# A change to a kernel

A Trainium2 kernel in raw Bass for eight cores. Each change is traced through the code before it is run; then its result is given, and at the end why.

## The inputs

From the reference program:

~~~python
kernel_name = 'mk_prb_d1_jaxref_1024_94cc3e'
def setup_inputs(seed: int = 0):
    np.random.seed(seed)
    _w = jnp.asarray
    def _L0_attn_setup():
        import jax, jax.numpy as jnp
        import numpy as np
        D_MODEL = 1024
        OMEGA_DIM = 64
        VQ_CODES = 256
        VQ_DIM = 64
        N_PARAMS = OMEGA_DIM * (OMEGA_DIM - 1) // 2
        TRIU_R, TRIU_C = np.triu_indices(OMEGA_DIM, k=1)
        RMS_EPS = 1e-06
        NORM_EPS = 1e-12
        def _normalize(v):
            n = jnp.linalg.norm(v, axis=-1, keepdims=True)
            return v / jnp.maximum(n, NORM_EPS)
        def _rmsnorm(x, w):
            ms = jnp.mean(x * x, axis=-1, keepdims=True)
            return x * jax.lax.rsqrt(ms + RMS_EPS) * w
        key = jax.random.key(seed)
        ks = jax.random.split(key, 12)
        B, L = (16, 4096)
        s = 0.02
        return {'x': jax.random.normal(ks[0], (B, L, D_MODEL), jnp.float32), 'omega_proj_w': jax.random.normal(ks[1], (N_PARAMS, D_MODEL), jnp.float32) * s, 'omega_proj_b': jnp.zeros((N_PARAMS,), jnp.float32), 'omega_out_w': jax.random.normal(ks[2], (D_MODEL, OMEGA_DIM), jnp.float32) * s, 'omega_out_b': jnp.zeros((D_MODEL,), jnp.float32), 'vq_proj_in_w': jax.random.normal(ks[3], (VQ_DIM, D_MODEL), jnp.float32) * s, 'vq_proj_in_b': jnp.zeros((VQ_DIM,), jnp.float32), 'vq_proj_out_w': jax.random.normal(ks[4], (D_MODEL, VQ_DIM), jnp.float32) * s, 'vq_proj_out_b': jnp.zeros((D_MODEL,), jnp.float32), 'codebook': jax.random.normal(ks[5], (VQ_CODES, VQ_DIM), jnp.float32), 'omega_mix': jnp.float32(0.1), 'vq_mix': jnp.float32(0.05), 'norm_w': jnp.ones((D_MODEL,), jnp.float32)}
    _L0_attn_in = _L0_attn_setup()
    def _L0_ffn_setup():
        import jax, jax.numpy as jnp
        import numpy as np
        def _binarize(w):
            alpha = jax.lax.stop_gradient(jnp.mean(jnp.abs(w), axis=1, keepdims=True))
            bw = alpha * jnp.sign(w)
            return w + jax.lax.stop_gradient(bw - w)
        key = jax.random.key(seed)
        k1, k2, k3, k4, k5 = jax.random.split(key, 5)
        D, H = (1024, 4096)
        x = jax.random.normal(k1, (64, 196, D), dtype=jnp.float32)
        w1 = jax.random.normal(k2, (H, D), dtype=jnp.float32) * 0.02
        b1 = jax.random.normal(k3, (H,), dtype=jnp.float32) * 0.02
        w2 = jax.random.normal(k4, (D, H), dtype=jnp.float32) * 0.02
        b2 = jax.random.normal(k5, (D,), dtype=jnp.float32) * 0.02
        return {'x': x, 'w1': w1, 'b1': b1, 'w2': w2, 'b2': b2}
    _L0_ffn_in = _L0_ffn_setup()
    _d = {
        "L0_attn_x": _L0_attn_in["x"],
        "L0_attn_omega_proj_w": _L0_attn_in["omega_proj_w"],
        "L0_attn_omega_proj_b": _L0_attn_in["omega_proj_b"],
        "L0_attn_omega_out_w": _L0_attn_in["omega_out_w"],
        "L0_attn_omega_out_b": _L0_attn_in["omega_out_b"],
        "L0_attn_vq_proj_in_w": _L0_attn_in["vq_proj_in_w"],
        "L0_attn_vq_proj_in_b": _L0_attn_in["vq_proj_in_b"],
        "L0_attn_vq_proj_out_w": _L0_attn_in["vq_proj_out_w"],
        "L0_attn_vq_proj_out_b": _L0_attn_in["vq_proj_out_b"],
        "L0_attn_codebook": _L0_attn_in["codebook"],
        "L0_attn_omega_mix": _L0_attn_in["omega_mix"],
        "L0_attn_vq_mix": _L0_attn_in["vq_mix"],
        "L0_attn_norm_w": _L0_attn_in["norm_w"],
        "L0_ffn_w1": _L0_ffn_in["w1"],
        "L0_ffn_b1": _L0_ffn_in["b1"],
        "L0_ffn_w2": _L0_ffn_in["w2"],
        "L0_ffn_b2": _L0_ffn_in["b2"],
    }
    _x0 = _d["L0_attn_x"]
    _d["L0_attn_x"] = jax.random.normal(jax.random.fold_in(jax.random.key(seed), 1), (16, 4096, 1024), dtype=_x0.dtype)
    del _x0
    return _d
~~~

## The kernel

This version passes the check below. Parts that the changes do not touch are left out, as marked.

~~~python
import dataclasses
import numpy as np
import concourse.bass as bass
import concourse.mybir as mybir
from concourse.bass_utils import run_bass_kernel_spmd
from contextlib import ExitStack
F32 = mybir.dt.float32
BF16 = mybir.dt.bfloat16
FP8 = mybir.dt.float8e4
ALU = mybir.AluOpType
AF = mybir.ActivationFunctionType
AX = mybir.AxisListType
B, L, D, H = 16, 4096, 1024, 4096
NCORE = 8
NB = B // NCORE
TCORE = NB * L
NGRP = TCORE // 128
NTILE = TCORE // 512
OD, VQN, VQD = 64, 256, 64
LN_EPS = 1e-5
RMS_EPS = 1e-6
NDEF = 4
LAG = 14
NOP = 35
PREP_O = {1: (8, 16), 2: (28, 32), 3: (32, 40), 4: (43, 51), 5: (54, 62)}
PREP_H = {2: (16, 28), 4: (40, 43), 5: (51, 54), 6: (62, 64)}
MEAN_AT = {2: 5, 6: 1}
TTR_O = {(2, 6): (0, 3), (2, 7): (3, 6), (3, 0): (30, 33),
         (6, 2): (0, 3), (6, 3): (3, 6), (6, 4): (6, 9), (6, 5): (9, 12), (6, 6): (12, 15), (6, 7): (15, 18)}
TTR_H = {3: (6, 30), 7: (18, 33)}
CHAIN_AT = {3: 1, 7: 0}
ALPHA_AT = {0: 0, 4: 1, 8: 2, 12: 3, 16: 4, 19: 5, 22: 6, 25: 7}
XN_AT = {0: 0, 5: 1, 14: 2, 21: 3}
SQ_AT = {8: 0, 15: 1, 22: 2, 29: 3}
LIE_AT = {3: 0, 10: 1, 17: 2, 24: 3}
def bc(ap, parts, free):
    return dataclasses.replace(ap, ap=[[0, parts]] + list(free))
def ramp_h1():
    order = []
    for i in range(32 + LAG):
        if i < 32:
            order.append((0, i))
        if i >= LAG:
            order.append((1, i - LAG))
    return order
RAMP = ramp_h1()
def z_order():
    order = []
    for t in range(NDEF, NTILE):
        order += [(t, j) for j in range(4)]
        if 9 <= t < 9 + NDEF:
            order += [(t - 9, j) for j in range(4)]
    return order
ZN = {tj: n for n, tj in enumerate(z_order())}
def rc(g):
    return 8 * (g // 4) + g % 4
def nmc(g):
    return rc(g) + 4
def h1_seq(t, m):
    if t < 2:
        return RAMP.index((t, m))
    return 32 * t + m
def signs_by(i):
    if i < LAG:
        return i + 5
    return min(64, LAG + 5 + (7 * (i - LAG)) // 5)
def o2_bank(o):
    if o < 6:
        return (3, 4, 5, 6, 7, 2)[o]
    return 3 + o % 2
def build_program():
    nc = bass.Bass("TRN2", target_bir_lowering=False)
    def din(name, shape):
        return nc.dram_tensor(name, shape, F32, kind="ExternalInput").ap()
    x_h = din("x", [TCORE, D])
    out_h = nc.dram_tensor("out", [TCORE, D], F32, kind="ExternalOutput").ap()
    w1_h = din("w1t", [32, 128, D])
    w2_h = din("w2t", [32, 128, D])
    b1_h = din("b1c", [128, 32])
    b2_h = din("b2", [1, D])
    gam_h = din("gam", [1, D])
    opw_h = din("opwz", [32, 96, D])
    opb_h = din("opbz", [96, 32])
    vqw_h = din("vqw", [VQD, D])
    vqb_h = din("vqb", [VQD, 1])
    stack_h = din("owstack", [128, D])
    rows_h = din("obrows", [2, D])
    cbT_h = din("cbT", [VQD, VQN])
    cbz_h = din("cbz", [128, 2 * 128])
    mix_h = din("mix", [1, 2])
    eye_h = din("eyef", [128, 128])
    rev_h = din("rev", [1, VQN])
    ctx = ExitStack()
    def sb(name, shape, dtp):
        return ctx.enter_context(nc.sbuf_tensor(name, shape, dtp))
    s1T = sb("s1T", [128, 32 * D], FP8)
    s2T = sb("s2T", [128, 32 * D], FP8)
    g0 = sb("g0", [128, 32 * 512], BF16)
    g1 = sb("g1", [128, 32 * 512], BF16)
    xn_a = sb("xn_a", [128, 8 * 512], BF16)
    am_reg = sb("am_reg", [128, 8 * 512], BF16)
    xbr = sb("xbr", [128, 2 * D], F32)
    xnb = sb("xnb", [128, 2 * D], BF16)
    pring = sb("pring", [128, 3 * D], F32)
    wreg = sb("wreg", [128, 6 * D], F32)
    acc = sb("acc", [128, D], F32)
    xh = sb("xh", [65, 5 * 512], BF16)
    stt = sb("stt", [128, 2 * NGRP], F32)
    eyef = sb("eyef_s", [128, 128], F32)
    ones128 = sb("ones128", [128, 128], F32)
    alpha1 = sb("alpha1", [128, 32], F32)
    b1c = sb("b1c_s", [128, 32], F32)
    konst = sb("konst", [128, 4], F32)
    st6 = sb("st6", [128, 2 * 12], F32)
    mv = sb("mv", [128, 4 * 2], F32)
    ve = sb("ve", [128, 4], F32)
    ms = sb("ms", [128, 4], F32)
    ve2 = sb("ve2", [128, 4], F32)
    rstd2 = sb("rstd2", [128, 4], F32)
    nmrs = sb("nmrs", [128, 1], F32)
    mixr = sb("mixr", [128, 2], F32)
    cbz = sb("cbz_s", [128, 2 * 128], F32)
    cbT = sb("cbT_s", [64, VQN], F32)
    cbn = sb("cbn", [128, 2], F32)
    opb_s = sb("opb_s", [96, 32], F32)
    P = sb("P", [96, 32], F32)
    vqb_s = sb("vqb_s", [64, 1], F32)
    vqc = sb("vqc", [64, 1], F32)
    vqs = sb("vqs", [1, 1], F32)
    vqn = sb("vqn", [1, 1], F32)
    mx = sb("mx", [1, 1], F32)
    sc_c = sb("sc_c", [128, 2], F32)
    ohc = sb("ohc", [128, 2], F32)
    km1 = sb("km1", [128, 65], F32)
    km2 = sb("km2", [2, 65], F32)
    U = sb("U", [64, 64], F32)
    omg = sb("omg", [64, 64], F32)
    om2 = sb("om2", [64, 64], F32)
    gt = sb("gt", [64, 64], F32)
    def over(base, name, shape, dtp, off):
        return nc.alloc_sbuf_tensor_at(name, shape, dtp, offset=nc.lookup_mloc(base).addr + off)
    zbuf = over(g1, "zbuf", [128, 4 * D], F32, 0)
    preb = over(g1, "preb", [128, 2 * D], F32, 16384)
    tmp = over(g1, "tmp", [128, 2 * 512], F32, 24576)
    junk = over(g1, "junk", [128, D], BF16, 28672)
    rowS = over(g1, "rowS", [1, VQN], F32, 30720)
    rev = over(g1, "rev_s", [1, VQN], F32, 31744)
    xnb_x = over(g1, "xnb_x", [128, 2 * D], BF16, 24576)
    xn_b = over(am_reg, "xn_b", [128, 8 * 512], BF16, 0)
    alpha2 = over(am_reg, "alpha2", [128, D], F32, 0)
    Mb = [over(am_reg, f"Mb{b}", [65, D], BF16, 4096 + 2048 * b) for b in range(2)]
    gamma_rep = over(wreg, "gamma_rep", [128, D], F32, 8192)
    b2_rep = over(wreg, "b2_rep", [128, D], F32, 12288)
    wab = over(wreg, "wab", [128, 8 * 128], F32, 12288)
    KB = [ctx.enter_context(nc.psum_tensor(f"K{i}", [128, 512], F32)) for i in range(8)]
    def sem(name):
        return ctx.enter_context(nc.semaphore(name))
    ld_p = [sem(f"ld_p{i}") for i in range(3)]
    ld_w = [sem(f"ld_w{i}") for i in range(4)]
    ld_q = [sem(f"ld_q{i}") for i in range(5)]
    ld_xb = [sem(f"ld_xb{i}") for i in range(2)]
    ld_tr = [sem(f"ld_tr{i}") for i in range(4)]
    ld_z = [sem(f"ld_z{i}") for i in range(4)]
    ld_d = [sem(f"ld_d{i}") for i in range(3)]
    ld_op = [sem(f"ld_op{i}") for i in range(4)]
    ld_eye = sem("ld_eye"); ld_b1 = sem("ld_b1"); ld_gb = sem("ld_gb"); ld_small = sem("ld_small")
    ld_late = sem("ld_late")
    st = [sem(f"st{j}") for j in range(4)]
    st_d = [sem(f"st_d{i}") for i in range(3)]
    pe_h1 = sem("pe_h1"); pe_o2 = sem("pe_o2"); pe_al = sem("pe_al"); pe_a2 = sem("pe_a2")
    pe_lie = sem("pe_lie"); pe_g1 = sem("pe_g1"); pe_ch = sem("pe_ch"); pe_fin = sem("pe_fin")
    act_sgn = sem("act_sgn"); act_gelu = sem("act_gelu"); act_xh = sem("act_xh")
    act_xn = sem("act_xn"); act_sq = sem("act_sq"); act_xnb = sem("act_xnb")
    dve_init = sem("dve_init"); dve_red = sem("dve_red"); dve_al = sem("dve_al"); dve_mv = sem("dve_mv")
    dve_nmr = sem("dve_nmr"); dve_acc = sem("dve_acc"); dve_ev = sem("dve_ev")
    dve_y = sem("dve_y"); dve_pre = sem("dve_pre"); dve_z = sem("dve_z"); dve_hs = sem("dve_hs")
    dve_hm = sem("dve_hm"); dve_ttr = sem("dve_ttr"); dve_par = sem("dve_par"); dve_ch = sem("dve_ch")
    dve_mb = sem("dve_mb"); dve_cbn = sem("dve_cbn")
    pool_rs = sem("pool_rs"); pool_r2 = sem("pool_r2"); pool_cbn = sem("pool_cbn"); pool_vq = sem("pool_vq")
    def xn_of(t):
        return xn_b if t == 1 else xn_a
    def g_of(t):
        return g1 if t == 1 else g0
    def xh_of(t):
        s = t if t < NDEF else NDEF
        return xh[:, 512 * s: 512 * (s + 1)]
    def ystage(t, j):
        if t < 2:
            return wslot(j)
        return zbuf[:, D * j: D * (j + 1)]
    def xslot(t, j):
        if t < NDEF:
            e = (4 * t + j) % 3
            return pring[:, D * e: D * (e + 1)]
        return zbuf[:, D * j: D * (j + 1)]
    def wslot(i):
        r = (0, 1, 4, 5)[i % 4]
        return wreg[:, D * r: D * (r + 1)]
    def op_ring(e):
        return wslot(e)
    def pslot(g):
        if g == 3:
            return preb[:, 0:D]
        if 4 <= g < 8:
            return zbuf[:, D * (g - 4): D * (g - 3)]
        return pring[:, D * (g % 3): D * (g % 3 + 1)]
    def rowbuf(t, j):
        if t < 2 and j >= 2:
            return xnb_x[:, D * (j - 2): D * (j - 1)]
        return xnb[:, D * (j % 2): D * (j % 2 + 1)]
    def p_landed(g):
        if 3 <= g < 8:
            return ld_q[g - 3], 16
        return ld_p[g % 3], 16 if g < 3 else 16 * ((g - 8) // 3 + 2)
    def sync_prog(sy):
        def prep_load(g):
            if 8 <= g < 11:
                sy.wait_ge(dve_acc, 8)
            elif g >= 11:
                sy.wait_ge(dve_acc, g - 2)
            sy.dma_start(out=pslot(g), in_=x_h[128 * g: 128 * (g + 1), :]).then_inc(p_landed(g)[0], 16)
        issued = {"x": 8}
        def prep_upto(last):
            for g in range(issued["x"], min(last + 1, NGRP)):
                prep_load(g)
            issued["x"] = max(issued["x"], last + 1)
        def xb_load(t, j):
            if 4 * t + j >= 10:
                sy.wait_ge(act_xnb, 4 * t + j - 1)
            sy.dma_start(out=xbr[:, D * (j % 2): D * (j % 2 + 1)],
                         in_=x_h[512 * t + 128 * j: 512 * t + 128 * (j + 1), :]).then_inc(ld_xb[j % 2], 16)
        def w_load(i):
            if i >= 4:
                sy.wait_ge(act_sgn, i - 3)
                sy.wait_ge(dve_red, i - 3)
            src = w1_h[i, :, :] if i < 32 else w2_h[i - 32, :, :]
            sy.dma_start(out=wslot(i), in_=src).then_inc(ld_w[i % 4], 16)
        def z_load(t, j):
            sy.wait_ge(st[j], 16 * t)
            sy.dma_start(out=zbuf[:, D * j: D * (j + 1)],
                         in_=x_h[512 * t + 128 * j: 512 * t + 128 * (j + 1), :]).then_inc(ld_z[j], 16)
        def turn(t, j):
            sy.wait_ge(act_xnb, 4 * t + j + 1)
            if t >= 2:
                sy.wait_ge(pe_h1, 32 * t)
            sy.dma_start_transpose(out=xn_of(t)[:].rearrange("p (c q) -> p c q", c=8)[:, :, 128 * j: 128 * (j + 1)],
                                   in_=rowbuf(t, j)).then_inc(ld_tr[j], 16)
        def def_load(d, j):
            e = 4 * d + j
            if e >= 3:
                sy.wait_ge(st_d[e % 3], 16 * (e // 3))
            else:
                sy.wait_ge(dve_acc, NGRP)
            sy.dma_start(out=xslot(d, j),
                         in_=x_h[512 * d + 128 * j: 512 * d + 128 * (j + 1), :]).then_inc(ld_d[e % 3], 16)
        def op_load(b, i):
            e = NOP * b + i
            if e < 4:
                sy.wait_ge(st[e], 32)
            elif (e - 4) % NOP < 33:
                sy.wait_ge(dve_ttr, 33 * ((e - 4) // NOP) + (e - 4) % NOP + 1)
            else:
                sy.wait_ge(pe_fin, (e - 4) // NOP + 1)
            slot = op_ring(e)
            if i < 32:
                sy.dma_start(out=slot[0:96, :], in_=opw_h[i, :, :]).then_inc(ld_op[e % 4], 16)
            elif i == 32:
                sy.dma_start(out=slot[0:64, :], in_=vqw_h[:, :]).then_inc(ld_op[e % 4], 16)
            elif i == 33:
                sy.dma_start(out=slot, in_=stack_h[:, :]).then_inc(ld_op[e % 4], 16)
            else:
                sy.dma_start(out=slot[0:2, :], in_=rows_h[:, :]).then_inc(ld_op[e % 4], 16)
        for g in range(4):
            prep_load(g)
        for i in range(4):
            w_load(i)
        for j in range(4):
            turn(0, j)
        for g in range(4, 8):
            prep_load(g)
        for i in range(4, 64):
            w_load(i)
            if 17 <= i < 21:
                turn(1, i - 17)
            if i == 50:
                prep_upto(10)
        xb_load(2, 0)
        xb_load(2, 1)
        for t in range(1, NTILE):
            if 2 <= t < NTILE - 1:
                xb_load(t + 1, 0)
                xb_load(t + 1, 1)
            if t >= NDEF:
                z_load(t, 2)
            if t in PREP_H:
                for g in range(*PREP_H[t]):
                    prep_upto(g + 3 if t == 2 else g + 2)
            if t >= NDEF:
                z_load(t, 3)
            if t == 2:
                sy.wait_ge(pe_o2, 16)
                sy.dma_start(out=rev[:, :], in_=rev_h[:, :]).then_inc(ld_late, 16)
                sy.dma_start(out=cbT[:, :], in_=cbT_h[:, :]).then_inc(ld_late, 16)
            if t in (2, 6):
                for i in range(4):
                    op_load(t // 4, i)
            if t in TTR_H:
                for i in range(TTR_H[t][0] + 4, min(TTR_H[t][1] + 4, NOP)):
                    op_load(t // 4, i)
            if 9 <= t < 9 + NDEF:
                for j in range(3):
                    def_load(t - 9, j)
            if t >= 2 and t < NTILE - 1:
                turn(t + 1, 0)
                xb_load(t + 1, 2)
                turn(t + 1, 1)
                xb_load(t + 1, 3)
            for u in range(8):
                if t in PREP_O and u < PREP_O[t][1] - PREP_O[t][0]:
                    prep_upto(PREP_O[t][0] + u + (3 if t == 1 else 2))
                if t >= 2 and t < NTILE - 1 and u == 0:
                    turn(t + 1, 2)
                    turn(t + 1, 3)
                if t == 1 and u == 5:
                    turn(2, 0)
                    xb_load(2, 2)
                if t == 1 and u == 6:
                    turn(2, 1)
                    xb_load(2, 3)
                if (t, u) in TTR_O:
                    for i in range(*TTR_O[(t, u)]):
# ... lines 332 to 337 left out
            if t == 1:
                turn(2, 2)
                turn(2, 3)
    def gpsimd_prog(g):
        def rs(gg):
            c = gg % 4
            g.wait_ge(dve_mv, gg + 1)
            g.tensor_tensor(ve[:, c: c + 1], mv[:, 2 * c + 1: 2 * c + 2], konst[:, 0:1], ALU.add)
            g.drain()
            g.tensor_tensor(stt[:, rc(gg): rc(gg) + 1], ve[:, c: c + 1], konst[:, 1:2], ALU.pow).then_inc(pool_rs, 1)
        def r2(n):
            c = n % 4
            g.wait_ge(act_sq, n + 1)
            g.tensor_tensor(ve2[:, c: c + 1], ms[:, c: c + 1], konst[:, 2:3], ALU.add)
            g.drain()
            g.tensor_tensor(rstd2[:, c: c + 1], ve2[:, c: c + 1], konst[:, 1:2], ALU.pow).then_inc(pool_r2, 1)
        def store(t, j):
            if t < NDEF:
                g.wait_ge(dve_ev, 8 * t + 2 * j + 2)
            else:
                g.wait_ge(dve_y, 8 * (t - NDEF) + 2 * j + 2)
            g.dma_start(out=out_h[512 * t + 128 * j: 512 * t + 128 * (j + 1), :],
                        in_=ystage(t, j)).then_inc(st[j], 16)
        def store_def(d, j):
            e = 4 * d + j
            g.wait_ge(dve_z, ZN[(d, j)] + 1)
            g.wait_ge(st[j], 16 * (d + 1))
            g.dma_start(out=out_h[512 * d + 128 * j: 512 * d + 128 * (j + 1), :],
                        in_=xslot(d, j), accum_op=ALU.add).then_inc(st_d[e % 3], 16)
# ... lines 367 to 426 left out
    def bc_cols(tl, col, n):
        a = tl[:, col: col + 1]
        return dataclasses.replace(a, ap=[list(a.ap[0]), [0, n]])
    def tensor_prog(t_):
# ... lines 431 to 446 left out
        def o2_unit(t, u):
# ... lines 448 to 450 left out
            if o < 8:
                t_.wait_ge(dve_ev, o - 5)
            else:
                t_.wait_ge(dve_ev, o - 1)
            bank = KB[o2_bank(o)]
            for k in range(32):
                if u == 0:
                    t_.wait_ge(act_gelu, h1_seq(t, k) + 1)
                mm = t_.matmul(bank[:, :], gsrc[:, 512 * k + 128 * j: 512 * k + 128 * (j + 1)],
                               s2T[:, D * k + 512 * hf: D * k + 512 * (hf + 1)],
                               start=(k == 0), stop=(k == 31))
            mm.then_inc(pe_o2, 1)
        def lie(t, j):
            n = ZN[(t, j)]
            if n >= 1:
                t_.wait_ge(dve_pre, n)
            if t == 7 and j == 0:
                t_.wait_ge(dve_hm, 2)
            t_.wait_ge(act_xh, t + 1)
            t_.wait_ge(dve_mb, t // 8 + 1)
            w = xh_of(t)[0:65, 128 * j: 128 * (j + 1)]
            M = Mb[t // 8]
            t_.matmul(KB[5][:, :], w, M[0:65, 0:512], start=True, stop=True)
            t_.matmul(KB[6][:, :], w, M[0:65, 512:1024], start=True, stop=True).then_inc(pe_lie, 1)
        def mean_rows(b):
            t_.wait_ge(dve_hs, b + 1)
            if b == 1:
                t_.wait_ge(dve_pre, ZN[(6, 3)] + 1)
            t_.matmul(KB[5][:, :], ones128[:, :], acc[:, 0:512], start=True, stop=True)
            t_.matmul(KB[6][:, :], ones128[:, :], acc[:, 512:1024], start=True, stop=True).then_inc(pe_g1, 1)
        def chain(b, step):
            mb = KB[7]
# ... lines 483 to 524 left out
        t_.wait_ge(dve_init, 2)
        for i in range(32 + LAG):
            if i < 32:
                h1(0, i)
            if i in ALPHA_AT:
                q = ALPHA_AT[i]
                t_.wait_ge(dve_red, 4 * q + 4)
                if q >= 2:
                    t_.wait_ge(dve_al, q - 1)
                t_.matmul(KB[6 + q % 2][:, :], ones128[:, :], wab[:, 512 * (q % 2): 512 * (q % 2 + 1)],
                          start=True, stop=True).then_inc(pe_al, 1)
            if i >= LAG:
                h1(1, i - LAG)
        t_.wait_ge(dve_al, 8)
        for k in range(32):
            t_.wait_ge(act_sgn, 33 + k)
            for o in range(5):
                j, hf = o // 2, o % 2
                mm = t_.matmul(KB[o2_bank(o)][:, :], g0[:, 512 * k + 128 * j: 512 * k + 128 * (j + 1)],
                               s2T[:, D * k + 512 * hf: D * k + 512 * (hf + 1)],
                               start=(k == 0), stop=(k == 31))
                if k == 31:
                    mm.then_inc(pe_o2, 1)
        t_.wait_ge(act_gelu, 64)
        for k in range(32):
# ... lines 550 to 553 left out
            mm = t_.matmul(KB[2][:, :], g0[:, 512 * k + 256: 512 * k + 384],
                           s2T[:, D * k + 512: D * k + 1024], start=(k == 0), stop=(k == 31))
        mm.then_inc(pe_o2, 1)
        o2_unit(0, 6)
# ... lines 558 to 575 left out
    def vector_prog(v):
        done = {"acc": 0}
        def stats(g):
            x = pslot(g)
            s = st6[:, 12 * (g % 2): 12 * (g % 2 + 1)]
            c = g % 4
            v.wait_ge(*p_landed(g))
            v.bn_stats(s[:, 0:6], x[:, 0:512])
            v.bn_stats(s[:, 6:12], x[:, 512:1024])
            v.drain()
            if g >= 4:
                v.wait_ge(pool_rs, g - 3)
            v.bn_aggr(mv[:, 2 * c: 2 * c + 2], s).then_inc(dve_mv, 1)
        def shift(g):
            c = g % 4
            v.wait_ge(pool_rs, g + 1)
            v.scalar_tensor_tensor(stt[:, nmc(g): nmc(g) + 1], mv[:, 2 * c: 2 * c + 1], -1.0,
                                   stt[:, rc(g): rc(g) + 1], ALU.mult, ALU.mult).then_inc(dve_nmr, 1)
        def accum(g):
            if g % 32 == 0:
                v.tensor_scalar(acc[:], pslot(g), stt[:, rc(g): rc(g) + 1], None, ALU.mult).then_inc(dve_acc, 1)
            else:
                v.scalar_tensor_tensor(acc[:], pslot(g), stt[:, rc(g): rc(g) + 1], acc[:],
                                       ALU.mult, ALU.add).then_inc(dve_acc, 1)
            v.drain()
        def accum_to(last):
            for g in range(done["acc"], last + 1):
                shift(g)
                accum(g)
            done["acc"] = last + 1
        def prep(g):
            stats(g)
            accum_to(g - 1)
        def red(i):
            q = i // 4
            v.wait_ge(ld_w[i % 4], 16 * (i // 4 + 1))
            if q >= 2:
                v.wait_ge(pe_al, q - 1)
            v.tensor_reduce(wab[:, 128 * (i % 8): 128 * (i % 8 + 1)],
                            wslot(i).rearrange("p (h c) -> p h c", c=8),
                            axis=AX.X, op=ALU.add, apply_absolute_value=True).then_inc(dve_red, 1)
        def diag(q):
            v.wait_ge(pe_al, q + 1)
            if q == 0:
                v.wait_ge(ld_eye, 16)
            for r in range(4):
                i = 4 * q + r
                dd = v.scalar_tensor_tensor(wab[:, 128 * (i % 8): 128 * (i % 8 + 1)],
                                            KB[6 + q % 2][:, 128 * r: 128 * (r + 1)], 1.0 / D, eyef[:, :],
                                            ALU.mult, ALU.mult, accum_out=alpha1[:, i: i + 1])
            dd.then_inc(dve_al, 1)
        def w2abs(kp):
            i = 32 + 2 * kp
            v.wait_ge(ld_w[i % 4], 16 * (i // 4 + 1))
            v.wait_ge(ld_w[i % 4 + 1], 16 * (i // 4 + 1))
            if kp == 0:
                lo, n, dst = 0, 2, 3
            elif kp % 2 == 0:
                lo, n, dst = 0, 3, 3
            else:
                lo, n, dst = 3, 3, 2
            v.tensor_reduce(wreg[:, D * dst: D * (dst + 1)],
                            wreg[:, D * lo: D * (lo + n)].rearrange("p (r d) -> p d r", r=n),
                            axis=AX.X, op=ALU.add, apply_absolute_value=True).then_inc(dve_red, 2)
            v.drain()
        def ev(o):
            t, u = o // 8, o % 8
# ... lines 643 to 645 left out
            if t < NDEF:
                if t in (1, 3) and hf == 0:
                    v.wait_ge(st[j], 16 * t)
                dst = ystage(t, j)[:, s]
            else:
                dst = tmp[:, 512 * (o % 2): 512 * (o % 2 + 1)]
            v.scalar_tensor_tensor(dst, KB[o2_bank(o)][:, :], 1.0, alpha2[:, s],
                                   ALU.mult, ALU.mult).then_inc(dve_ev, 1)
        def add_z(o):
            t, u = o // 8, o % 8
            j, hf = u // 2, u % 2
            if t >= NDEF:
                zz = zbuf[:, D * j + 512 * hf: D * j + 512 * hf + 512]
                v.tensor_tensor(zz, zz, tmp[:, 512 * (o % 2): 512 * (o % 2 + 1)], ALU.add).then_inc(dve_y, 1)
        def pre(n):
            v.wait_ge(act_xn, n + 1)
            v.wait_ge(pe_lie, n + 1)
            b = D * (n % 2)
            v.tensor_tensor(preb[:, b: b + 512], preb[:, b: b + 512], KB[5][:, :], ALU.add)
            v.tensor_tensor(preb[:, b + 512: b + D], preb[:, b + 512: b + D], KB[6][:, :],
                            ALU.add).then_inc(dve_pre, 1)
        def fin(t, j):
            n = ZN[(t, j)]
            pb = preb[:, D * (n % 2): D * (n % 2 + 1)]
            xs = xslot(t, j)
            v.wait_ge(pool_r2, n + 1)
            if n == 0:
                v.wait_ge(ld_gb, 32)
            v.scalar_tensor_tensor(pb, pb, rstd2[:, n % 4: n % 4 + 1], gamma_rep[:], ALU.mult, ALU.mult)
            v.drain()
            v.tensor_tensor(xs, xs, pb, ALU.add)
            v.drain()
            v.tensor_tensor(xs, xs, b2_rep[:], ALU.add).then_inc(dve_z, 1)
        def hsum(b):
            v.tensor_reduce(nmrs[:, :], stt[:, 64 * b: 64 * (b + 1)].rearrange(
                "p (t a j) -> p t a j", a=2, j=4)[:, :, 1, :], axis=AX.XY, op=ALU.add)
            v.drain()
            v.tensor_scalar(acc[:], acc[:], nmrs[:, 0:1], None, ALU.add).then_inc(dve_hs, 1)
        def hm(b):
            v.wait_ge(pe_g1, b + 1)
            v.tensor_scalar(acc[:, 0:512], KB[5][:, :], 1.0 / L, None, ALU.mult)
            v.tensor_scalar(acc[:, 512:1024], KB[6][:, :], 1.0 / L, None, ALU.mult).then_inc(dve_hm, 1)
            v.drain()
        def ttr(b, i):
            e = NOP * b + i
            r = op_ring(e)
            v.wait_ge(ld_op[e % 4], 16 * (e // 4 + 1))
            n = 96 if i < 32 else 64
            dst = P[:, i: i + 1] if i < 32 else vqc[:, 0:1]
            v.scalar_tensor_tensor(r[0:n, :], r[0:n, :], 1.0, acc[0:n, :], ALU.mult, ALU.mult,
                                   accum_out=dst).then_inc(dve_ttr, 1)
        def params(b):
            v.drain()
            if b == 0:
                v.wait_ge(ld_small, 96)
            v.tensor_tensor(P[:, :], P[:, :], opb_s[:, :], ALU.add)
            v.tensor_tensor(vqc[:, :], vqc[:, :], vqb_s[:, :], ALU.add).then_inc(dve_par, 1)
        def cb_norm():
            v.wait_ge(ld_small, 96)
            for u in range(2):
                cc = v.scalar_tensor_tensor(tmp[:, 0:64], cbz[:, 128 * u + 64: 128 * u + 128], 1.0,
                                            cbz[:, 128 * u + 64: 128 * u + 128],
                                            ALU.mult, ALU.mult, accum_out=cbn[:, u: u + 1])
                v.drain()
            cc.then_inc(dve_cbn, 1)
        def cb_norm_inv():
            v.wait_ge(pool_cbn, 1)
            v.tensor_scalar_max(cbn[:, :], cbn[:, :], 1e-12)
            v.drain()
            v.reciprocal(cbn[:, :], cbn[:, :])
            v.drain()
        def chain(b, step):
            mb = KB[7]
# ... lines 719 to 725 left out
            if step == 1:
                v.wait_ge(pool_vq, b + 1)
                v.tensor_scalar_max(vqn[:, :], vqs[:, :], 1e-12)
                v.tensor_tensor(omg[:, :], U[:, :], mb[0:64, 128:192], ALU.subtract)
                v.drain()
                v.reciprocal(vqn[:, :], vqn[:, :])
                v.tensor_tensor(gt[:, :], eyef[0:64, 0:64], omg[:, :], ALU.subtract)
                v.drain()
                v.tensor_scalar(rowS[:, :], mb[0:1, 256:512], vqn[:, 0:1], None, ALU.mult)
                v.drain()
                v.reduce_max(mx[:, :], rowS[:, :], axis=AX.X)
                v.drain()
                v.scalar_tensor_tensor(rowS[:, :], rowS[:, :], mx[:, 0:1], rev[:, :], ALU.is_ge, ALU.mult)
                v.drain()
                v.reduce_max(mx[:, :], rowS[:, :], axis=AX.X)
                v.drain()
                v.tensor_scalar(rowS[:, :], rev[:, :], mx[:, 0:1], None, ALU.is_equal).then_inc(dve_ch, 1)
            if step == 2:
                v.tensor_copy(om2[:, :], mb[0:64, 192:256])
                v.scalar_tensor_tensor(gt[:, :], mb[0:64, 192:256], -0.5, gt[:, :], ALU.mult, ALU.add)
                v.tensor_copy(ohc[:, :], mb[:, 68:70]).then_inc(dve_ch, 1)
            if step == 3:
                v.drain()
                v.scalar_tensor_tensor(gt[:, :], mb[0:64, 0:64], 1.0 / 6.0, gt[:, :], ALU.mult, ALU.add)
                v.drain()
                v.tensor_scalar(km1[0:64, 0:64], gt[:, :], mixr[0:64, 0:1], None, ALU.mult)
                v.tensor_scalar(km1[64:128, 64:65], mb[64:128, 72:73], mixr[64:128, 1:2], None,
                                ALU.mult).then_inc(dve_ch, 1)
            if step == 4:
                v.wait_ge(pe_fin, b + 1)
                v.tensor_copy(Mb[b][0:65, 0:512], KB[5][0:65, :])
                v.tensor_copy(Mb[b][0:65, 512:1024], KB[6][0:65, :]).then_inc(dve_mb, 1)
        v.memset(konst[:, 0:1], LN_EPS)
        v.memset(konst[:, 1:2], -0.5)
        v.memset(konst[:, 2:3], RMS_EPS)
        v.drain()
        v.memset(konst[:, 3:4], 0.5).then_inc(dve_init, 1)
        v.memset(ones128[:], 1.0)
        v.memset(km1[:], 0.0)
        v.memset(km2[:], 0.0)
        v.memset(xh[64:65, :], 1.0)
        v.drain()
        v.memset(nmrs[:], 0.0).then_inc(dve_init, 1)
        stats(0)
        for g in range(1, 4):
            stats(g)
            shift(g - 1)
        shift(3)
        for i in range(4):
            red(i)
        accum(0)
        diag(0)
        accum(1)
        for i in range(4, 8):
            red(i)
        diag(1)
        stats(4)
        for g in range(5, 8):
            stats(g)
            shift(g - 1)
        shift(7)
        for i in range(8, 12):
            red(i)
        diag(2)
        accum(2)
        accum(3)
        for i in range(12, 16):
            red(i)
        diag(3)
        for g in range(4, 8):
            accum(g)
        done["acc"] = 8
        for i in range(16, 32):
            red(i)
            if i % 4 == 3:
                diag(i // 4)
        v.drain()
        for kp in range(16):
            w2abs(kp)
        v.wait_ge(pe_a2, 1)
        v.tensor_scalar(alpha2[:, 0:512], KB[0][:, :], 1.0 / H, None, ALU.mult)
        v.tensor_scalar(alpha2[:, 512:1024], KB[1][:, :], 1.0 / H, None, ALU.mult)
        v.drain()
        for o in range(7):
            ev(o)
        for t in range(1, NTILE):
            if t >= 2:
                ev(8 * t - 1)
                v.drain()
                add_z(8 * t - 1)
                if 9 <= t - 1 < 9 + NDEF:
                    fin(t - 10, 3)
            if t == 2:
                for g in range(*PREP_H[2]):
                    prep(g)
            if t == 3:
                cb_norm()
                for i in range(*TTR_H[3]):
                    ttr(0, i)
                cb_norm_inv()
            if t >= NDEF:
                for j in range(4):
                    if t in PREP_H and j < PREP_H[t][1] - PREP_H[t][0]:
                        prep(PREP_H[t][0] + j)
                    if t == 7:
                        for i in range(18 + 4 * j, min(22 + 4 * j, 33)):
                            ttr(1, i)
                    pre(ZN[(t, j)])
                    if j >= 1:
                        fin(t, j - 1)
                fin(t, 3)
                if t == 6:
                    accum_to(63)
                    hsum(1)
                if t == 7:
                    params(1)
            for u in range(8):
                o = 8 * t + u - 1
                if u >= 1 or t == 1:
                    ev(o)
                v.drain()
                if u >= 1:
                    add_z(o)
                if t in MEAN_AT and u == MEAN_AT[t]:
                    hm(t // 4)
                if (t, u) in TTR_O:
                    for i in range(*TTR_O[(t, u)]):
                        ttr(t // 4, i)
                if t == 3 and u == 0:
                    params(0)
                if t in CHAIN_AT and 0 <= u - CHAIN_AT[t] < 5:
                    chain(t // 4, u - CHAIN_AT[t])
                if t in PREP_O and u < PREP_O[t][1] - PREP_O[t][0]:
                    prep(PREP_O[t][0] + u)
                if t == 2 and u == 4:
                    accum_to(31)
                    hsum(0)
                if 9 <= t < 9 + NDEF:
                    if u % 2 == 1:
                        pre(ZN[(t - 9, u // 2)])
                    elif u >= 2:
                        fin(t - 9, u // 2 - 1)
        o = 8 * NTILE - 1
        ev(o)
        v.drain()
        add_z(o)
    def scalar_prog(s):
        def sgn(i):
            s.wait_ge(ld_w[i % 4], 16 * (i // 4 + 1))
            dst = s1T[:, D * i: D * (i + 1)] if i < 32 else s2T[:, D * (i - 32): D * (i - 31)]
            src = wslot(i)
            s.activation(dst, src, AF.Sign, saturate=False).then_inc(act_sgn, 1)
        def gelu(t, m):
            q = h1_seq(t, m)
            s.wait_ge(pe_h1, q + 1)
            if t == 0 and m % 4 == 0:
                s.wait_ge(dve_al, m // 4 + 1)
            if t == 0 and m == 0:
                s.wait_ge(ld_b1, 16)
            if t == 1 and m == 0:
                s.wait_ge(dve_acc, 8)
            s.activation(g_of(t)[:, 512 * m: 512 * (m + 1)], KB[q % 3][:, :], AF.Gelu,
                         bias=b1c[:, m: m + 1], scale=alpha1[:, m: m + 1]).then_inc(act_gelu, 1)
        def rows(t, j):
            n = 4 * t + j
            if t < 2:
                src = pslot(n)
            else:
                src = xbr[:, D * (j % 2): D * (j % 2 + 1)]
                s.wait_ge(ld_xb[j % 2], 16 * (2 * (t - 2) + j // 2 + 1))
            s.wait_ge(dve_nmr, n + 1)
            if t == 1 or n in (8, 9):
                s.wait_ge(ld_tr[j], 16 * t)
            if n >= 10:
                s.wait_ge(ld_tr[(n - 2) % 4], 16 * ((n - 2) // 4 + 1))
            s.activation(rowbuf(t, j), src, AF.Identity, bias=stt[:, nmc(n): nmc(n) + 1],
                         scale=stt[:, rc(n): rc(n) + 1]).then_inc(act_xnb, 1)
        def head(t):
            for j in range(4):
                s.wait_ge(ld_tr[j], 16 * (t + 1))
            if t > NDEF:
                s.wait_ge(pe_lie, ZN[(t - 1, 3)] + 1)
            s.activation(xh_of(t)[0:64, :], xn_of(t)[0:64, 0:512], AF.Identity).then_inc(act_xh, 1)
        def xn(t, j):
            n = ZN[(t, j)]
            gg = 4 * t + j
            if t < NDEF:
                e = 4 * t + j
                s.wait_ge(ld_d[e % 3], 16 * (e // 3 + 1))
            else:
                s.wait_ge(ld_z[j], 16 * (t - NDEF + 1))
                s.wait_ge(dve_nmr, gg + 1)
            if n >= 2:
                s.wait_ge(dve_z, n - 1)
            s.activation(preb[:, D * (n % 2): D * (n % 2 + 1)], xslot(t, j), AF.Identity,
                         bias=stt[:, nmc(gg): nmc(gg) + 1],
                         scale=stt[:, rc(gg): rc(gg) + 1]).then_inc(act_xn, 1)
        def sq(t, j):
            n = ZN[(t, j)]
            s.wait_ge(dve_pre, n + 1)
            if n >= 4:
                s.wait_ge(pool_r2, n - 3)
            s.drain()
            s.activation(junk[:, :], preb[:, D * (n % 2): D * (n % 2 + 1)], AF.Square, scale=1.0 / 32.0,
                         accum_out=ms[:, n % 4: n % 4 + 1]).then_inc(act_sq, 1)
        s.wait_ge(dve_init, 1)
        s.activation(ms[:, 0:1], konst[:, 0:1], AF.Square)
        for j in range(4):
            rows(0, j)
        for i in range(32 + LAG):
            for w in range(signs_by(i - 1) if i else 0, signs_by(i)):
                sgn(w)
            if i < 32:
                gelu(0, i)
            if i == 2:
                head(0)
            if 9 <= i < 13:
                rows(1, i - 9)
            if i >= LAG:
                gelu(1, i - LAG)
            if i == LAG + 1:
                head(1)
        for w in range(signs_by(31 + LAG), 64):
            sgn(w)
        for j in range(4):
            rows(2, j)
        for t in range(2, NTILE):
            head(t)
            for m in range(32):
                if t >= NDEF and m in XN_AT:
                    xn(t, XN_AT[m])
                gelu(t, m)
                if t >= NDEF and m in SQ_AT:
                    sq(t, SQ_AT[m])
            if t < NTILE - 1:
                rows(t + 1, 0)
                rows(t + 1, 1)
            if 9 <= t < 9 + NDEF:
                xn(t - 9, 0)
                xn(t - 9, 1)
            if t < NTILE - 1:
                rows(t + 1, 2)
                rows(t + 1, 3)
            if 9 <= t < 9 + NDEF:
                d = t - 9
                sq(d, 0)
                xn(d, 2)
                sq(d, 1)
                xn(d, 3)
                sq(d, 2)
                sq(d, 3)
    with nc.Block() as block:
        @block.tensor
        def _(eng):
            tensor_prog(eng)
        @block.vector
        def _(eng):
            vector_prog(eng)
        @block.scalar
        def _(eng):
            scalar_prog(eng)
        @block.sync
        def _(eng):
            sync_prog(eng)
        @block.gpsimd
        def _(eng):
            gpsimd_prog(eng)
    return nc, ctx
def _lay_upper(rows, width):
    r, c = np.triu_indices(OD, k=1)
    full = np.zeros((OD, OD, width), dtype=np.float32)
    full[r, c] = rows.reshape(OD * (OD - 1) // 2, width)
    outp = np.zeros((32, 96, width), dtype=np.float32)
    outp[:, 0:64] = full[:, 32:64].transpose(1, 0, 2)
    outp[:, 64:96] = full[0:32, 0:32].transpose(1, 0, 2)
    return outp
def kernel(**inputs):
    def f32(key):
        return np.ascontiguousarray(np.asarray(inputs[key], dtype=np.float32))
# ... lines 1005 to 1039 left out
~~~

## The check

Each version is built for the chip and then run in the instruction-level simulator with its race detector on. The run must end, and the outputs must be finite and agree with the reference within bounds. A version can fail by a data race, a semaphore race, a deadlock, NaN or inf, wrong values, a read of memory that it has not written, or a refusal by the build. The simulator fills memory that was never written with NaN and refuses most reads of bytes that still belong to an earlier tile.

## Change 1, to the kernel above

~~~diff
--- before.py
+++ after.py
@@ -20,7 +20,7 @@
 LN_EPS = 1e-5
 RMS_EPS = 1e-6
 NDEF = 4
-LAG = 14
+LAG = 6
 NOP = 35
 PREP_O = {1: (8, 16), 2: (28, 32), 3: (32, 40), 4: (43, 51), 5: (54, 62)}
 PREP_H = {2: (16, 28), 4: (40, 43), 5: (51, 54), 6: (62, 64)}
@@ -29,7 +29,7 @@
          (6, 2): (0, 3), (6, 3): (3, 6), (6, 4): (6, 9), (6, 5): (9, 12), (6, 6): (12, 15), (6, 7): (15, 18)}
 TTR_H = {3: (6, 30), 7: (18, 33)}
 CHAIN_AT = {3: 1, 7: 0}
-ALPHA_AT = {0: 0, 4: 1, 8: 2, 12: 3, 16: 4, 19: 5, 22: 6, 25: 7}
+ALPHA_AT = {0: 0, 5: 1, 8: 2, 12: 3, 16: 4, 20: 5, 24: 6, 28: 7}
 XN_AT = {0: 0, 5: 1, 14: 2, 21: 3}
 SQ_AT = {8: 0, 15: 1, 22: 2, 29: 3}
 LIE_AT = {3: 0, 10: 1, 17: 2, 24: 3}
@@ -63,7 +63,7 @@
 def signs_by(i):
     if i < LAG:
         return i + 5
-    return min(64, LAG + 5 + (7 * (i - LAG)) // 5)
+    return min(64, LAG + 5 + (8 * (i - LAG + 1)) // 5)
 def o2_bank(o):
     if o < 6:
         return (3, 4, 5, 6, 7, 2)[o]
@@ -145,7 +145,9 @@
     junk = over(g1, "junk", [128, D], BF16, 28672)
     rowS = over(g1, "rowS", [1, VQN], F32, 30720)
     rev = over(g1, "rev_s", [1, VQN], F32, 31744)
-    xnb_x = over(g1, "xnb_x", [128, 2 * D], BF16, 24576)
+    x1buf = over(s2T, "x1buf", [128, 4 * D], F32, 8192)
+    xnb_x = over(s2T, "xnb_x", [128, 2 * D], BF16, 24576)
+    x0last = over(s2T, "x0last", [128, D], F32, 28672)
     xn_b = over(am_reg, "xn_b", [128, 8 * 512], BF16, 0)
     alpha2 = over(am_reg, "alpha2", [128, D], F32, 0)
     Mb = [over(am_reg, f"Mb{b}", [65, D], BF16, 4096 + 2048 * b) for b in range(2)]
@@ -200,9 +202,9 @@
         return wslot(e)
     def pslot(g):
         if g == 3:
-            return preb[:, 0:D]
+            return x0last[:, :]
         if 4 <= g < 8:
-            return zbuf[:, D * (g - 4): D * (g - 3)]
+            return x1buf[:, D * (g - 4): D * (g - 3)]
         return pring[:, D * (g % 3): D * (g % 3 + 1)]
     def rowbuf(t, j):
         if t < 2 and j >= 2:
@@ -276,12 +278,14 @@
             w_load(i)
         for j in range(4):
             turn(0, j)
-        for g in range(4, 8):
-            prep_load(g)
+            prep_load(4 + j)
         for i in range(4, 64):
             w_load(i)
-            if 17 <= i < 21:
-                turn(1, i - 17)
+            if i == 7:
+                for j in range(3):
+                    turn(1, j)
+            if i == 9:
+                turn(1, 3)
             if i == 50:
                 prep_upto(10)
         xb_load(2, 0)
@@ -773,32 +777,26 @@
         shift(3)
         for i in range(4):
             red(i)
-        accum(0)
-        diag(0)
-        accum(1)
-        for i in range(4, 8):
-            red(i)
-        diag(1)
         stats(4)
         for g in range(5, 8):
             stats(g)
             shift(g - 1)
+        diag(0)
         shift(7)
-        for i in range(8, 12):
-            red(i)
-        diag(2)
-        accum(2)
-        accum(3)
-        for i in range(12, 16):
-            red(i)
-        diag(3)
-        for g in range(4, 8):
-            accum(g)
-        done["acc"] = 8
+        for q in range(1, 4):
+            for i in range(4 * q, 4 * q + 4):
+                red(i)
+            diag(q)
+            accum(2 * q - 2)
+            accum(2 * q - 1)
         for i in range(16, 32):
             red(i)
             if i % 4 == 3:
                 diag(i // 4)
+            if i == 19:
+                accum(6)
+                accum(7)
+                done["acc"] = 8
         v.drain()
         for kp in range(16):
             w2abs(kp)
@@ -874,6 +872,8 @@
             s.wait_ge(ld_w[i % 4], 16 * (i // 4 + 1))
             dst = s1T[:, D * i: D * (i + 1)] if i < 32 else s2T[:, D * (i - 32): D * (i - 31)]
             src = wslot(i)
+            if i == 40:
+                s.wait_ge(dve_acc, 8)
             s.activation(dst, src, AF.Sign, saturate=False).then_inc(act_sgn, 1)
         def gelu(t, m):
             q = h1_seq(t, m)
@@ -882,8 +882,6 @@
                 s.wait_ge(dve_al, m // 4 + 1)
             if t == 0 and m == 0:
                 s.wait_ge(ld_b1, 16)
-            if t == 1 and m == 0:
-                s.wait_ge(dve_acc, 8)
             s.activation(g_of(t)[:, 512 * m: 512 * (m + 1)], KB[q % 3][:, :], AF.Gelu,
                          bias=b1c[:, m: m + 1], scale=alpha1[:, m: m + 1]).then_inc(act_gelu, 1)
         def rows(t, j):
@@ -932,15 +930,21 @@
         s.activation(ms[:, 0:1], konst[:, 0:1], AF.Square)
         for j in range(4):
             rows(0, j)
+        for i in range(4):
+            sgn(i)
+        rows(1, 0)
+        sgn(4)
+        rows(1, 1)
+        rows(1, 2)
         for i in range(32 + LAG):
-            for w in range(signs_by(i - 1) if i else 0, signs_by(i)):
+            for w in range(signs_by(i - 1) if i else 5, signs_by(i)):
                 sgn(w)
             if i < 32:
                 gelu(0, i)
-            if i == 2:
+            if i == 1:
+                rows(1, 3)
+            if i == 4:
                 head(0)
-            if 9 <= i < 13:
-                rows(1, i - 9)
             if i >= LAG:
                 gelu(1, i - LAG)
             if i == LAG + 1:
~~~

### Trace

1. Hunks in order.
   - `LAG` goes from 14 to 6, which changes RAMP, `h1_seq`, and the PE and ACT ramp loops.
   - `ALPHA_AT` moves alpha matmuls 1, 5, 6 and 7 to i = 5, 20, 24 and 28.
   - `signs_by` gets slope 8/5 and a +1.
   - `x1buf`, `xnb_x` and `x0last` are laid over s2T; `pslot` follows.
   - Sync interleaves `prep_load(4 + j)` with turn(0, j), and moves turn(1, j) to w_load 7 and 9.
   - DVE reorders stats, red, diag and accum.
   - ACT waits for `dve_acc` 8 at sgn(40) instead of at gelu(1, 0).
   - ACT issues sgn(0..4), rows(1, 0..2), rows(1, 3) and head(0) at new places.

2. Overlay on s2T. It is 32·1024 FP8, so 32768 bytes per partition. x1buf takes 8192 to 24576, xnb_x 24576 to 28672, x0last 28672 to 32768. They are disjoint, and the end is exactly the end of s2T. FP32 starts are multiples of 4, and the transposes' sources are on 32-byte boundaries relative to s2T.

3. Who overwrites these bytes, and when? sgn(i) for i ≥ 32 writes bytes 1024·(i−32) onward. sgn(40) is the first to touch 8192, behind `s.wait_ge(dve_acc, 8)`. That count covers accum(0..7), and so DVE's earlier reads through stats as well.
   sgn(56) reaches xnb_x. Its transposes are complete by head(1), at ACT i = 7, which waits `ld_tr[j]` ≥ 32 for all j; sgn(56) is far later on ACT. The ACT reads of x1buf and x0last precede act_xnb, then turn, then ld_tr, then head(1). The chain closes this.

4. Does gelu(1, 0) without its dve_acc wait overwrite live data in g1? The printed early users of g1 were `preb` for g = 3, `zbuf` for g = 4..7 and `xnb_x`; all now sit in s2T. The remaining printed users (tmp in cb_norm and the rev load after `pe_o2` 16 among them) come after the ramp. The wait has no printed object left.

5. Row buffers and startup. rows(1, j) waits `ld_tr[j]` ≥ 16, so turn(0, j) has landed before its row buffer is reused.
   Sync: turn(0, 0) needs act_xnb 1, then prep_load(4), and so on up to prep_load(7), which needs act_xnb 4. rows(0, 3) needs dve_nmr 4, given by shift(3) before any red.
   stats(4..7) then receive their loads. rows(1, 0..2) need dve_nmr 5, 6, 7, all given before diag(0). sgn(4) needs w_load(4), which needs act_sgn 1 and dve_red 1. There is no cycle here.
   diag(0) needs the PE's alpha 0 at i = 0, with dve_red 4 reached. shift(7) follows diag(0); rows(1, 3) comes after gelu(0, 1). turn(1, 3) after w_load(9) needs act_xnb 8, and w_load(9) needs act_sgn 6, given by sgn(5) at ACT i = 1. All of these can be met.

6. Alpha 1 moved to i = 5. gelu(0, 4) waits dve_al 2, hence diag(1), hence pe_al 2, after h1(0, 5). That is q = 5, bank 2, whose previous holder is q = 2, gelu(0, 2), earlier on ACT than gelu(0, 4). The alpha needs dve_red 8; w_load(7) needs act_sgn 4. It can proceed.

7. Later alphas against their gelus. gelu(0, 8) needs diag(2), PE i = 8, after h1(0, 8) with q = 10; its bank was held by q = 7, gelu(1, 0), at ACT i = 6. The pattern holds equally at 12, 16, 20, 24 and 28, as far as the gelu waits go.

8. Now the signs, which run ahead of the gelus in each ACT iteration. Question: can sgn(w) wait on a load that needs a red, which sits behind a diag, which needs a PE step that needs a later gelu? The links are:
   - sgn(w) waits `ld_w[i % 4], 16 * (i // 4 + 1)`.
   - w_load(i) waits `dve_red, i - 3`.
   - DVE does red in groups of four, with diag(q) after each, in order.
   - diag(q) waits `pe_al, q + 1`, given at the ALPHA_AT step after `h1(0, i)`.

9. Values of signs_by: i = 6 gives 12, i = 9 gives 17, i = 10 gives 19, i = 11 gives 20, i = 12 gives 11 + 56//5 = 22, i = 13 gives 11 + 64//5 = 23, i = 14 gives 11 + 72//5 = 25.
   At ACT i = 12 the last sign is 21: w_load(21) needs dve_red 18, so red(17), behind diag(3), behind PE i = 12 and h1(0, 12), q = 18. Its bank needs gelu q = 15, (1, 4), at ACT i = 10. Done already, so this passes.
   At i = 13 the last sign is 22: dve_red 19, also behind diag(3). Passes.

10. At ACT i = 14 the signs are 23 and 24, before `gelu(0, i)`. sgn(24) needs `ld_w[0]` ≥ 112, the seventh load on that semaphore, which is w_load(24). That load waits dve_red 21, so red(20) must be done.
    In the DVE loop over 16 to 31, i = 19 runs diag(4) before red(20). diag(4) waits pe_al 5, the alpha with q = 4, at `16: 4`: on the PE after h1(0, 16).

11. Where is the PE then? With LAG = 6, (0, i) has q = 6 + 2(i−6) and (1, k) has q = 7 + 2k. Completed gelus through ACT i = 13 are (0, 13), q = 20, and (1, 7), q = 21.
    ACT reads `KB[q % 3]`, so q = 25, h1(1, 9), reuses the bank of q = 22, gelu(0, 14). That gelu stands behind sgn(24) on ACT's in-order queue. h1(0, 16), q = 26, needs the bank of q = 23, gelu(1, 8), also in ACT i = 14.
    The body of h1 is left out (lines 431 to 446), so its exact wait is not visible; but three banks with gelu as their reader require the PE to hold for that gelu.

12. The cycle: sgn(24) → w_load(24) → red(20) → diag(4) → alpha 4 at PE i = 16 → h1(1, 9) → gelu(0, 14) → sgn(24). Could another increment of dve_red supply 21? Only red and w2abs add to it, and w2abs follows all reds. Could pe_al come earlier? The only printed alpha with q = 4 is that one.

13. Was this cycle there before? With LAG = 14, iteration 14 ran sgn up to 18 and iteration 19 up to 19 + 35//5 = 26, so sgn(25) needed red(21) behind diag(4) at PE i = 16, already reachable. The alphas at 19, 22 and 25 stayed ahead of the signs. The new slope and start outrun the alphas.

14. Weighing: the overlays and the moved dve_acc wait hold. The sign schedule forms a wait cycle that depends on program order only, so it occurs on every schedule, before any output. All four involved queues (ACT, SP, DVE, PE) stand still. The unseen h1 wait is the only reservation; without it a bank race would take its place. The forecast is a deadlock in the ramp at ACT iteration 14.

Verdict before the run: it deadlocks (chance of passing: 4 in 100).

### Result

The version deadlocked.

~~~text
DeadlockException: Deadlock detected!
simulate(): machine quiescent with 5 timeline(s) still parked — deadlock:
  Core 0: ACT waits for SP, SP waits for DVE, DVE waits for PE, PE waits for ACT.
  Core 0: ACT is stuck at I-12248 (EventSemaphore, just before kernel.py:877): ld_w0 (Sem103) is 96 and must be >= 112. SP I-14200 (DMACopy, kernel.py:239) would add 16, but comes 1 instruction after I-14199, where SP is stuck; 9 more instructions would add to it.
  Core 0: SP is stuck at I-14199 (EventSemaphore, just before kernel.py:239): dve_red (Sem156) is 20 and must be >= 21. DVE I-10070 (TensorReduce, kernel.py:618) would add 1, but comes 11 instructions after I-10059, where DVE is stuck; 27 more instructions would add to it.
  Core 0: DVE is stuck at I-10059 (EventSemaphore, just before kernel.py:627): pe_al (Sem143) is 4 and must be >= 5. PE I-340 (Matmult, kernel.py:538) would add 1, but comes 21 instructions after I-319, where PE is stuck; 3 more instructions would add to it.
  Core 0: PE is stuck at I-319 (EventSemaphore, just before kernel.py:448): act_gelu (Sem150) is 22 and must be >= 23. ACT I-12251 (Activation, kernel.py:885) would add 1, but comes 3 instructions after I-12248, where ACT is stuck; 489 more instructions would add to it.
  Core 0: PL is stuck at I-15024 (EventSemaphore, just before kernel.py:385): pe_a2 (Sem144) is 0 and must be >= 1. PE I-910 (Matmult, kernel.py:557) would add 1, but comes 591 instructions after I-319, where PE is stuck.
~~~

## Trying a fix

Step 12 of the trace found it: `ld_w0` 96 of 112 is sgn(24), `dve_red` 20 of 21 is w_load(24), `pe_al` 4 of 5 is diag(4), `act_gelu` 22 of 23 is h1(1, 9). Signs 28, 32 and 36 outrun alphas 5, 6 and 7 likewise; `ALPHA_AT` must precede them.

~~~diff
--- before.py
+++ after.py
@@ -30,5 +30,5 @@
 TTR_H = {3: (6, 30), 7: (18, 33)}
 CHAIN_AT = {3: 1, 7: 0}
-ALPHA_AT = {0: 0, 5: 1, 8: 2, 12: 3, 16: 4, 20: 5, 24: 6, 28: 7}
+ALPHA_AT = {0: 0, 5: 1, 8: 2, 12: 3, 15: 4, 18: 5, 20: 6, 23: 7}
 XN_AT = {0: 0, 5: 1, 14: 2, 21: 3}
 SQ_AT = {8: 0, 15: 1, 22: 2, 29: 3}
~~~

Signs 24, 28, 32 and 36 first appear at ACT iterations 14, 17, 19 and 22. Alphas at 15, 18, 20 and 23 need gelus only through 13, 16, 18 and 21. Their reds need signs 15, 19, 23 and 27, issued by iterations 9, 11, 14 and 16. No ring or bank changes. The margin is one iteration; left-out lines could still hold a user of the moved buffers, a modest risk. Chance of passing: 85 in 100.

The patched version passed the check.

The patched version passed, though it was not run on a chip. The run confirms that alphas 4 to 7 at 15, 18, 20 and 23 break the cycle. No run tested the four positions apart, so the need for the last three rests on the recount. The patch cures the fault by program order and adds no wait. It gives up only the change's places for those alphas; the lag, the sign slope and the overlays stay.

## Why change 1 failed

The rule is that an in-order queue cannot pass an unmet wait, so a producer must not stand behind work that waits for it. It comes from the code and the message. The starting kernel first issued sgn(24) at ACT iteration 19, when PE could already pass `16: 4`. A chip would hang too: the Trainium skill's debugging page names unsatisfiable semaphore waits as a usual cause.

The trace in hindsight. The forecast of a deadlock at ACT iteration 14 was right, and by the real cause. Steps 10 to 12 decided it and hold.

The `signs_by` values 12, 17, 19, 20, 22, 23 and 25 recount correctly, as does iteration 19's 26 in the starting kernel, which is a count, so that the last sign there is sgn(25).

Step 11 rested on the left-out h1 wait, inferred from three banks. PE's stop one gelu short settles that doubt, so step 14's alternative of a bank race falls away. The overlays and waits of steps 2 to 5 are supported by the pass of the patched version, which leaves those lines alone.

To carry over. When a ramp's lag, sign schedule or alpha schedule changes, tabulate for each ACT iteration the furthest sign issued. Then follow its load through dve_red and the preceding diag to the PE position of that alpha, and check that no gelu needed there stands later on ACT.
